# A change to a kernel

A Trainium2 kernel in raw Bass. Each change is traced through the code before it is run; then its result is given, and at the end why.

## The inputs

From the reference program:

~~~python
kernel_name = 'mk_cond_seq_d2_seqx_r4_29cc88'
~~~

The reference program's inputs, by name, type and shape:

~~~text
x: float32 [2, 1024, 288]
cond_1152: float32 [2, 288]
L0_cond_P: float32 [288, 64]
L0_cond_W: float32 [2016, 288]
L0_cond_b: float32 [2016]
L1_cond_qkv_w: float32 [288, 864]
L1_cond_qkv_b: float32 [864]
L1_cond_proj_w: float32 [288, 288]
L1_cond_proj_b: float32 [288]
L1_cond_fc1_w: float32 [288, 1152]
L1_cond_fc1_b: float32 [1152]
L1_cond_fc2_w: float32 [1152, 288]
L1_cond_fc2_b: float32 [288]
L1_cond_ada_w: float32 [288, 1728]
L1_cond_ada_b: float32 [1728]
~~~

## The kernel

This version passes the check below. Parts that the changes do not touch are left out, as marked.

~~~python
from contextlib import ExitStack
import concourse.bass as bass
from concourse import mybir
F32 = mybir.dt.float32
F16 = mybir.dt.float16
ALU = mybir.AluOpType
ACT = mybir.ActivationFunctionType
AX = mybir.AxisListType
B, T, D = 2, 1024, 288
R = 64
H, DH = 16, 18
MLP = 4 * D
P = 128
NT = B * T // P
CH = 512
NCH = B * T // CH
TPC = CH // P
BLK = ((0, 128), (128, 128), (256, 32))
NF = MLP // P
NSKEW = R * (R - 1) // 2
WTILES = 16
WROWS = NSKEW // WTILES
SQUARINGS = 16
FINE = 64.0
EPS = 1e-6
def build(nc, x, c, pmat, wskew, bskew, qkv_w, qkv_b, proj_w, proj_b, fc1_w, fc1_b, fc2_w, fc2_b, ada_w, ada_b, out):
    with ExitStack() as ctx:
        def sb(name, shape, dt=F32):
            return ctx.enter_context(nc.sbuf_tensor(name, shape, dt))
        def sem(name):
            return ctx.enter_context(nc.semaphore(name))
        psum = ctx.enter_context(nc.psum_tensor("psum", [P, 8, 512], F32))
        bank = [psum[:, i, :] for i in range(8)]
        X = sb("X", [P, NT, D])
        big = sb("big", [P, 22528])
        WL = big[0:WROWS, 0:WTILES * D].rearrange("p (t n) -> p t n", t=WTILES)
        o = WTILES * D
        ZT = big[:, 0:T]
        ROT = big[:, T:T + D]
        AD = big[:, T + D:T + 3 * D].rearrange("p (g n) -> p g n", g=2)
        ADA = big[:, o:o + 18 * D].rearrange("p (b n) -> p b n", b=3)
        o += 18 * D
        SWP = big[:, o:o + 3 * D].rearrange("p (b n) -> p b n", b=3)
# ... lines 44 to 46 left out
        SCB = big[0:WROWS, o:o + 2 * D].rearrange("p (b n) -> p b n", b=B)
        o += 6 * D
        SB2 = big[0:1, o:o + D]
        assert o + D <= 22528 - 3 * B * T
        XT = big[:, 22528 - 3 * B * T:22528].rearrange("p (b t) -> p b t", b=3)
        stage = sb("stage", [P, 18 * D])
        SWQ = stage[:, 0:9 * D].rearrange("p (b n) -> p b n", b=3)
        SW2 = stage[:, 9 * D:18 * D].rearrange("p (b n) -> p b n", b=NF)
        JUNK = stage[0:WROWS, 11 * D:15 * D].rearrange("p (a n) -> p a n", a=4)
        WQ = sb("WQ", [P, 5, 3 * D], F16)
        WP = sb("WP", [P, 5, D], F16)
# ... lines 58 to 60 left out
        GATE = sb("GATE", [P, 2, B, D])
        MOD = sb("MOD", [P, 4, 3, B])
        ident = sb("ident", [P, P])
        ones = sb("ones", [P, P])
        scratch = sb("scratch", [P, 9320])
        used = [0]
        def part(rows, *dims):
            n = 1
            for d in dims:
                n *= d
            a = scratch[0:rows, used[0]:used[0] + n]
            used[0] += n
            if len(dims) == 2:
                a = a.rearrange("p (a b) -> p a b", a=dims[0])
            if len(dims) == 3:
                a = a.rearrange("p (a b c) -> p a b c", a=dims[0], b=dims[1])
            return a
        VR = part(WROWS, 2, B, WTILES)
        BR = part(WROWS, WTILES)
        ADAB = part(1, 6 * D)
        SC32 = part(P, 3, 32)
        below = part(R, R)
        lowrow = sb("lowrow", [P, 1])
        TWO = part(P, P)
        II = part(P, P)
        PS = part(P, 3, R)
        PT2 = part(P, D)
        CT = part(P, 3, B)
        SC = part(P, 3, 3, B)
        G = part(R, 2 * R)
        A = part(R, R)
        RI = part(R, R)
        SG = part(R, R)
        RHO = part(R, R)
        ROWS = part(R, 4, R)
        CG = part(R, R)
        CA = part(R, R)
        RA = part(R, R)
        DJ = part(R, 2, R)
        dg = part(R, 8)
        V2 = part(P, R)
        UP = part(R, B, R)
        NEGI = part(R, R)
        XX = part(P, 2 * R)
        YY = part(P, 2, 2 * R)
        T1 = part(P, R)
        NTs = part(P, R)
        ST = sb("ST", [P, 2, 8, NT])
        MV = sb("MV", [P, 2, NT, 2])
        BN = sb("BN", [P, 2, 6])
        FOUR = sb("FOUR", [1, P], F16)
        SELV = sb("SELV", [P, DH], F16)
        MX = sb("MX", [P, NCH, 64])
        MR = sb("MR", [P, NCH, 64], F16)
        RD = sb("RD", [P, 2, 16])
        o = 0
        DX = D + 64
        XN = scratch[:, o:o + 2 * TPC * DX].rearrange("p (a t n) -> p a t n", a=2, t=TPC)
        o += 2 * TPC * DX
        T32 = scratch[:, o:o + 2 * CH].rearrange("p (a n) -> p a n", a=2)
        VG = scratch[:, o:o + 2 * CH].rearrange("p (a g d) -> p a g d", a=2, g=16)
        o += 2 * CH
        OT = [scratch[:, o + a_ * 5 * CH // 2:o + a_ * 5 * CH // 2 + CH] for a_ in range(2)]
        HT = scratch[:, o:o + 5 * CH].bitcast(F16).rearrange("p (a s n) -> p a s n", a=2, s=5)
        o += 5 * CH
        QS = scratch[:, o:o + 4 * CH].bitcast(F16).rearrange("p (a s n) -> p a s n", a=4, s=2)
        assert o + 4 * CH <= 9320
        QKT = [big[:, 14336:22528].bitcast(F16).rearrange("p (w c) -> p w c", w=2),
               big[:, 0:8192].bitcast(F16).rearrange("p (w c) -> p w c", w=2)]
        VT = big[:, 8192:12288].bitcast(F16)
        E = big[:, 12288:12288 + 3 * CH].rearrange("p (a n) -> p a n", a=3)
        CST = big[:, 12288 + 3 * CH:14336].bitcast(F16)
        MASKQ, MASKK = CST[0:8, 0:CH], CST[0:9, CH:2 * CH]
        AO = stage[:, 0:NT * D].rearrange("p (b a e c d) -> p b a e c d", b=B, a=8, e=2, c=8)
        GT = [big[:, 0:NF * CH].bitcast(F16).rearrange("p (s f n) -> p s f n", s=2, f=NF),
              big[:, NF * CH:2 * NF * CH].bitcast(F16).rearrange("p (s f n) -> p s f n", s=2, f=NF)]
        G32 = big[:, 2 * NF * CH:2 * NF * CH + 2 * CH].rearrange("p (a n) -> p a n", a=2)
        YT = big[:, 2 * (NF + 1) * CH:2 * (NF + 1) * CH + 6 * D].rearrange("p (a n) -> p a n", a=6)
        vd = nc.dram_tensor("skew_entries", [B, NSKEW], F32, kind="Internal").ap()
        qkd = nc.dram_tensor("qkv_halves", [2, NCH, 3 * D, CH], F16, kind="Internal").ap()
        in_p, in_c, in_w, in_br, in_ada, in_adab = (sem(n) for n in ("in_p", "in_c", "in_w", "in_br", "in_ada", "in_adab"))
        in_wq, in_wp, in_w1, in_w2 = (sem(n) for n in ("in_wq", "in_wp", "in_w1", "in_w2"))
        in_x = [sem(f"in_x{i}") for i in range(NCH)]
# ... lines 144 to 175 left out
        s_ready, exp_done = sem("s_ready"), sem("exp_done")
        vg_psum, vg_ready, pv_ready, o_sum, o_norm = (sem(n) for n in ("vg_psum", "vg_ready", "pv_ready", "o_sum", "o_norm"))
        proj_ready, proj_mul, x_mid = sem("proj_ready"), sem("proj_mul"), sem("x_mid")
        fc1_ready, gelu_sb, g_high, g_low = sem("fc1_ready"), sem("gelu_sb"), sem("g_high"), sem("g_low")
        fc2_ready, y_mul, y_ready = sem("fc2_ready"), sem("y_mul"), sem("y_ready")
        y_out = [sem(f"y_out{i}") for i in range(6)]
        xn_main = sem("xn_main")
        vg_clear, ot_ready, o_turned = sem("vg_clear"), sem("ot_ready"), sem("o_turned")
        PIV = [bank[0], bank[1]]
        AROW = [bank[2], bank[5]]
        FILL = [bank[3], bank[4]]
        EXPM = bank[6]
        MISC = bank[7]
        SPREAD = [MISC, EXPM]
        work = ["P'", (0, 0), (0, 1), (0, 2), (2, 0), (2, 1), (2, 2), (1, 0), (0, 3), (1, 1), (1, 2), (3, 0), (3, 1), (3, 2),
                "ada 0", "ada 1", (1, 3), "mod"]
        ADA_ROWS = ((0, 1, 3, 4), (2, 5))
        FG = len(work)
        NFILL = FG + 4
        XDONE = [work.index((i + 2, 2)) + 1 for i in range(2)]
        pieces = []
        for n, w in enumerate(work):
            pieces += [(n, p_) for p_ in range({"P'": 2, "mod": 1}.get(w, 4 if w[0] == "a" else 6 if w[1] == 3 else 4))]
        last_piece = {n: i for i, (n, _) in enumerate(pieces)}
        FIRST = 4
        PER = 2
        ROWS_AT = 4
        V_AT = 6
        V_PER = 2
        EXP_AT = 43
        NEXP = 3 + SQUARINGS
        LAG = 2
        assert FIRST + len(pieces) // PER < R + LAG and EXP_AT + NEXP + 2 < R + LAG
        TURN1_AT = 4
        TURN_AT = 2
        def modulated(n):
            return n if n < NCH else n - NCH
        TRB = [bank[0], bank[1]]
        QB = [bank[2], bank[5], bank[6]]
        MXB, SB, VB, PO, OB = [bank[3], bank[4]], [bank[0], bank[1]], bank[2], [bank[5], bank[6]], bank[7]
        FB = [bank[2], bank[3], bank[4]]
        YB = [bank[5], bank[6]]
        PARTS = ((0, 0, P), (1, 1, P), (2, 0, P), (3, 1, P), (0, 2, P), (1, 3, P), (4, 4, 98))
        MT = [(126 * m, min(126, 3 * D - 126 * m)) for m in range(7)]
        NQ = len(MT)
        UNITS = 16 * NCH
        QSCALE = 8.0
        MROW = 16.0
        MASK = (240.0, -60000.0)
        HALVES = 3 * DH
        MROWS = HALVES + 8
        LEAD = 32
        AHEAD = (2, 2, 2, 2, 2, 3, 3)
        assert sum(AHEAD) == 16 and len(AHEAD) == NQ and LEAD == 2 * 16
        NORMS = [(0, TPC * n, TPC) for n in range(NCH)] + [(1, 8 * b, 8) for b in range(B)]
        BEHIND = 2
        def operand(n, w, u, g, rows):
            r = R * (n % 2)
            return QKT[n // 2][r:r + rows, w, 4 * u + g:4 * u + g + 64 * P - 63:64]
        block = ctx.enter_context(nc.Block())
        @block.sync
        def _(sp):
            for b, (r0, n) in enumerate(BLK):
                sp.dma_start(PS[0:n, b, :], pmat[r0:r0 + n, :]).then_inc(in_p, 16)
            sp.wait_ge(ct_clear, 1)
            for b, (r0, n) in enumerate(BLK):
                sp.dma_start(CT[0:n, b, :], c[:, r0:r0 + n].rearrange("b p -> p b"), allow_slow_non_contiguous=True).then_inc(in_c, 16)
            sp.dma_start(WL, wskew.rearrange("(p t) n -> p t n", p=WROWS)).then_inc(in_w, 16)
            for i in (0, 2, 1, 3):
                b, a = divmod(TPC * i, 8)
                sp.dma_start(X[:, TPC * i:TPC * i + TPC, :], x[b].rearrange("(p a) d -> p a d", a=8)[:, a:a + TPC, :]).then_inc(in_x[i], 16)
            sp.dma_start(BR, bskew.rearrange("(p t) -> p t", p=WROWS)).then_inc(in_br, 16)
            def staged(w, bias, dst, s_):
                sp.dma_start(dst[:, 0:2, :], w[0:2 * P, :].rearrange("(b p) n -> p b n", p=P)).then_inc(s_, 16)
                for g in range(3):
                    sp.dma_start(dst[32 * g:32 * g + 32, 2, :], w[2 * P:D, :]).then_inc(s_, 16)
                for g in range(2):
                    sp.dma_start(dst[96 + g:97 + g, 2, :], bias.rearrange("(a n) -> a n", a=1)).then_inc(s_, 16)
            staged(qkv_w, qkv_b, SWQ, in_wq)
            sp.dma_start(ADAB[:, :], ada_b.rearrange("(a n) -> a n", a=1)).then_inc(in_adab, 16)
            for b, (r0, n) in enumerate(BLK):
                sp.dma_start(ADA[0:n, b, :], ada_w[r0:r0 + n, :]).then_inc(in_ada, 16)
            sp.wait_ge(v_all, 1)
            sp.dma_start(vd.rearrange("b (p t) -> p b t", p=WROWS), VR[:, 1]).then_inc(v_out_done, 16)
            sp.wait_ge(v_out_done, 16)
            sp.wait_ge(up_clear, 1)
            for i in range(R - 1):
                at = i * (2 * R - 1 - i) // 2
                sp.dma_start(UP[i:i + 1, :, i + 1:R], vd[:, at:at + R - 1 - i].unsqueeze(0),
                             allow_slow_non_contiguous=True).then_inc(up_in, 16)
            sp.dma_start(SW2, fc2_w.rearrange("(b p) n -> p b n", p=P)).then_inc(in_w2, 16)
            sp.dma_start(SB2[:, :], fc2_b.rearrange("(a n) -> a n", a=1)).then_inc(in_w2, 16)
            staged(proj_w, proj_b, SWP, in_wp)
            staged(fc1_w, fc1_b, SW1, in_w1)
            def halves_out(n):
                for m, (f0, k) in enumerate(MT):
                    idx = NQ * n + m
                    sp.wait_ge(qk_low, idx + 1)
                    sp.dma_start(qkd[:, n, f0:f0 + k, :].rearrange("c f n -> f c n"), QS[0:k, idx % 4, :, :]).then_inc(qk_out[idx % 4], 16)
                for j in range(4):
                    sp.wait_ge(qk_out[j], 16 * len(range(j, NQ * (n + 1), 4)))
            def rows_in(dst, r, n, half, w, s_):
                sp.dma_start(dst[r:r + DH, :].rearrange("p (h c) -> p h c", h=H),
                             qkd[half, n, D * w:D * w + D, :].rearrange("(h d) c -> d h c", h=H)).then_inc(s_, 16)
            def qk_rows(n):
                for w, halves in ((0, (0, 1, 0)), (1, (0, 0, 1))):
                    for c_, half in enumerate(halves):
                        rows_in(QKT[n // 2][:, w, :], R * (n % 2) + DH * c_, n, half, w, qk_in[n])
            def v_rows(n):
                for half in range(2):
                    rows_in(VT, R * (n % 2) + DH * half, n, half, 2, v_in[n])
            def const_rows(n):
                r = R * (n % 2) + HALVES
                for w, k, src in ((0, 8, MASKQ), (1, 9, MASKK)):
                    sp.dma_start(QKT[n // 2][r:r + k, w, :].rearrange("p (h c) -> p h c", h=H),
                                 src.unsqueeze(1).broadcast_to([k, H, CH])).then_inc(att_rows[n // 2], 16)
            def max_row(n):
                sp.wait_ge(mx_half, n + 1)
                r = R * (n % 2) + MROWS
                sp.dma_start(QKT[n // 2][r:r + 1, 0, :].rearrange("p (j u) -> p j u", j=P), MR[:, n, :]).then_inc(max_in[n], 16)
            sp.wait_ge(att_const, 1)
            sp.wait_ge(fill_done, FG)
            const_rows(0)
            const_rows(1)
# ... lines 300 to 326 left out
        def _(pool):
            steps = [0]
            def chain(ins):
                steps[0] += 1
                ins.then_inc(pool_step, 1)
                pool.wait_ge(pool_step, steps[0])
# ... lines 333 to 337 left out
            chain(pool.affine_select(out=below[:, :], in_=below[:, :], compare_op=ALU.is_gt, fill=0.0, base=0,
                                     pattern=[[-1, R]], channel_multiplier=1))
            chain(pool.memset(SC32[:, :, :], 0.0))
            chain(pool.memset(ones[:, :], 1.0))
            pool.tensor_copy(G[:, R:2 * R], ident[0:R, 0:R]).then_inc(consts, 1)
            pool.wait_ge(consts, 1)
# ... lines 344 to 377 left out
            for dst, value, keep in ((MASKQ, MASK[0], ALU.is_equal), (MASKK[0:8], MASK[1], ALU.not_equal)):
                chain(pool.memset(dst, value))
                sel = pool.affine_select(out=dst.rearrange("p (m c) -> p m c", m=8), in_=dst.rearrange("p (m c) -> p m c", m=8),
                                         compare_op=keep, fill=0.0, base=0, pattern=[[-1, 8], [0, 64]], channel_multiplier=1)
                chain(sel) if dst is MASKQ else sel.then_inc(att_const, 1)
            for t in range(NT):
                pool.wait_ge(proj_mul, t + 1)
                pool.tensor_tensor(X[:, t, :], X[:, t, :], YT[:, t % 6, :], ALU.add).then_inc(x_mid, 1)
        @block.tensor
        def _(pe):
            pe.wait_ge(consts, 1)
            pe.wait_ge(in_p, 48)
            for b, (r0, n) in enumerate(BLK):
                mm = pe.matmul(MISC[0:R, 0:R], PS[0:n, b, :], PS[0:n, b, :], start=(b == 0), stop=(b == 2))
            mm.then_inc(gram, 1)
            def filler(n, p_):
                f = FILL[n % 2]
                if p_ == 0 and n >= 2:
                    pe.wait_ge(fill_done, n - 1)
                if work[n] == "P'":
                    for b, (r0, k) in enumerate(BLK):
                        mm = pe.matmul(f[R * p_:R * p_ + R, r0:r0 + k], PS[0:k, b, :], ident[0:k, 0:k], start=True, stop=True)
                elif work[n] == "mod":
                    pe.wait_ge(fill_done, work.index("ada 0") + 1)
                    for b, (r0, k) in enumerate(BLK):
                        mm = pe.transpose(f[0:k, P * b:P * b + P], AD[:, 0, r0:r0 + k], ident[:, :])
                elif work[n][0] == "a":
                    if p_ == 0:
                        pe.wait_ge(in_ada, 48)
                        pe.wait_ge(in_adab, 16)
                        pe.wait_ge(silu, 1)
                    for j, v in enumerate(ADA_ROWS[int(work[n][-1])]):
                        o_, cols = f[32 * j:32 * j + 32, 0:D], slice(D * v, D * v + D)
                        if p_ < 3:
                            k = BLK[p_][1]
                            mm = pe.matmul(o_, SC32[0:k, p_, :], ADA[0:k, p_, cols], start=(p_ == 0), stop=False)
                        else:
                            mm = pe.matmul(o_, ones[0:1, 0:32], ADAB[:, cols], start=False, stop=True)
                elif work[n][1] < 3:
                    i, b = work[n]
                    if b == 0 and p_ == 0:
                        pe.wait_ge(in_x[i], 16)
                    r0, k = BLK[b]
                    mm = pe.transpose(f[0:k, P * p_:P * p_ + P], X[:, TPC * i + p_, r0:r0 + k], ident[:, :])
                else:
                    i = work[n][0]
                    if p_ == 0:
                        pe.wait_ge(fill_done, XDONE[i])
                    half, b = divmod(p_, 3)
                    r0, k = BLK[b]
                    for h in range(2):
                        c0 = CH * (i + 2 * h) + CH // 2 * half
                        mm = pe.matmul(f[R * h:R * h + R, CH // 2 * half:CH // 2 * (half + 1)], PS[0:k, b, :],
                                       XT[0:k, b, c0:c0 + CH // 2], start=(b == 0), stop=(b == 2))
                if pieces[last_piece[n]] == (n, p_):
                    mm.then_inc(fill_ready, 1)
            def gate(n):
                f = MISC
                pe.wait_ge(fill_done, n)
                g, b = divmod(n - FG, 2)
                row = 32 * g + b
                pe.matmul(f[:, 0:D], ident[0:R, row:row + 1].broadcast_to([R, P]), AD[0:R, 1, :], start=True, stop=True).then_inc(fill_ready, 1)
            def skew_matrix():
                pe.wait_ge(consts, 2)
                pe.wait_ge(up_in, 16 * (R - 1))
                for b in range(B):
                    o_ = EXPM[R * b:R * b + R, 0:R]
                    pe.matmul(o_, ident[0:R, 0:R], UP[:, b, :], start=True, stop=False)
                    mm = pe.matmul(o_, UP[:, b, :], NEGI[:, :], start=False, stop=True)
                mm.then_inc(skew_psum, 1)
            def exp_step(n):
                if n == 0:
                    pe.wait_ge(skew_ready, 2)
                pe.wait_ge(exp_sb, n + 1)
                src = YY[:, n % 2, :]
                for h in range(2):
                    cols = slice(R * h, R * h + R)
                    for b in range(B):
                        g = slice(R * b, R * b + R)
                        lhs = (XX if n < 3 else src)[g, R - R * h:2 * R - R * h]
                        mm = pe.matmul(EXPM[g, cols], lhs, src[g, cols], start=True, stop=True)
                mm.then_inc(exp_psum, 1)
            for k in range(R + LAG):
                if k < R:
# ... lines 462 to 464 left out
                    pe.matmul(PIV[k % 2][0:R, k:R + k + 1], ident[0:R, k:k + 1].broadcast_to([R, R]), G[:, k:R + k + 1],
                              start=True, stop=True).then_inc(piv_row, 1)
                own = pieces[max(0, PER * (k - FIRST)):max(0, PER * (k - FIRST + 1))]
                if 0 <= k - EXP_AT - 3 < NEXP:
                    exp_step(k - EXP_AT - 3)
                for n, p_ in own[:1]:
                    filler(n, p_)
                j = k - LAG
                if 0 <= j < R - 1:
                    one = ident[0:R, j:j + 1].broadcast_to([R, R])
                    pe.wait_ge(row_ready, j + 1)
                    pe.matmul(AROW[j % 2][0:R, j:R], one, ROWS[:, j % 4, j:R], start=True, stop=False)
                    pe.wait_ge(a_new, j + 1)
                    pe.matmul(AROW[j % 2][0:R, j:R], NEGI[:, j:j + 1].broadcast_to([R, R]), A[:, j:R], start=False, stop=False)
                    pe.wait_ge(a_sign, j + 1)
                    pe.matmul(AROW[j % 2][0:R, j:R], SG[:, j:j + 1].broadcast_to([R, R]), A[:, j:R],
                              start=False, stop=True).then_inc(a_row, 1)
                for n, p_ in own[1:]:
                    filler(n, p_)
                if k == ROWS_AT:
                    pe.wait_ge(silu, 1)
                    for b in range(B):
                        for kb, (r0, n) in enumerate(BLK):
                            mm = pe.matmul(SPREAD[b][:, r0:r0 + n], SC32[0:n, kb, b:b + 1].broadcast_to([n, P]), ident[0:n, 0:n],
                                           start=True, stop=True)
                        mm.then_inc(row_psum, 1)
                if k == EXP_AT:
# ... lines 492 to 495 left out
            for b in range(B):
                g = slice(R * b, R * b + R)
                mm = pe.matmul(EXPM[g, 0:R], last[g, R:2 * R], V2[g, :], start=True, stop=True)
            mm.then_inc(rot_psum, 1)
            pe.wait_ge(rot_sb, 1)
            for b in range(B):
                g = slice(R * b, R * b + R)
                mm = pe.matmul(MISC[g, 0:R], T1[g, :], V2[g, :], start=True, stop=True)
            mm.then_inc(rot_psum, 1)
            pe.wait_ge(rot_sb, 2)
            for b in range(B):
                g = slice(R * b, R * b + R)
                mm = pe.matmul(PIV[0][g, 0:D], NTs[g, :], PT2[g, :], start=True, stop=True)
            mm.then_inc(rot_psum, 1)
            pe.wait_ge(rot_sb, 3)
            pe.wait_ge(fill_done, FG)
            def delta(t):
                if t >= 2:
                    pe.wait_ge(x_rot, t - 1)
                b, a = divmod(t, 8)
                g = slice(R * b, R * b + R)
                pe.matmul(FILL[t % 2][:, 0:D], ZT[g, P * a:P * a + P], ROT[g, :], start=True, stop=True).then_inc(delta_ready, 1)
            def turn(n):
                attended = NCH <= n < 2 * NCH
                if attended:
                    pe.wait_ge(o_norm, 8 * ((n - NCH) // 2 + 1))
                else:
                    pe.wait_ge(xn_ready, modulated(n) + 1)
                for b, (r0, k) in enumerate(BLK):
                    idx = 3 * n + b
                    if idx >= 2:
                        pe.wait_ge(split_done if NCH <= (idx - 2) // 3 < 2 * NCH else cast_done, idx - 1)
                    f = TRB[idx % 2]
                    for j in range(TPC):
                        cols = slice(P * j, P * j + P)
                        rows = 96 if b == 2 else P
                        if not attended:
                            mm = pe.transpose(f[0:rows, cols], XN[:, n % 2, j, r0:r0 + rows], ident[:, :])
                            continue
                        at = D * (TPC * (n - NCH) + j) + r0
                        if b < 2:
                            mm = pe.transpose(f[:, cols], stage[:, at:at + P], ident[:, :])
                        else:
                            for g in range(3):
                                mm = pe.matmul(f[32 * g:32 * g + 32, cols], stage[:, at:at + 32], ident[:, :], start=True, stop=True)
                    mm.then_inc(tr_ready, 1)
            def maxima(s_):
                n, u = divmod(s_, 16)
                if u == 0:
                    pe.wait_ge(qk_in[n], 96)
# ... lines 546 to 550 left out
                for g in range(4):
                    mm = pe.matmul(MXB[s_ % 2][:, P * g:P * g + P], operand(n, 0, u, g, MROWS), operand(n, 1, u, g, MROWS),
                                   start=True, stop=True)
                mm.then_inc(mx_ready, 1)
            def qkv(n):
# ... lines 556 to 558 left out
                    pe.wait_ge(ht_ones, 2)
                for m, (f0, k) in enumerate(MT):
                    if m == TURN_AT and n + 1 < NCH:
                        turn(n + 1)
                    idx = NQ * n + m
                    if idx >= 3:
                        pe.wait_ge(qk_low, idx - 2)
                    for p_, (a_, w_, r) in enumerate(PARTS):
                        mm = pe.matmul(QB[idx % 3][0:k, :], WQ[0:r, w_, f0:f0 + k], HT[0:r, n % 2, a_, :], start=(p_ == 0), stop=(p_ == 6))
                    mm.then_inc(qk_ready, 1)
                    for s_ in range(AHEAD[m] if n >= 2 else 0):
                        maxima(16 * (n - 2) + sum(AHEAD[:m]) + s_)
                    if m < TPC and n + 2 < NCH:
                        delta(TPC * (n + 2) + m)
                    if n == 0 and m >= NQ - 4:
                        gate(FG + m - (NQ - 4))
            for t in range(TPC + 2):
                delta(t)
            turn(0)
            for t in range(TPC + 2, 2 * TPC):
                delta(t)
            for n in range(NCH):
                qkv(n)
            def scores(s_):
                n, u = divmod(s_, 16)
                if u == 0:
                    pe.wait_ge(max_in[n], 16)
                if s_ >= 2:
                    pe.wait_ge(exp_done, s_ - 1)
                for g in range(4):
                    mm = pe.matmul(SB[s_ % 2][:, P * g:P * g + P], operand(n, 1, u, g, MROWS + 1), operand(n, 0, u, g, MROWS + 1),
                                   start=True, stop=True)
                mm.then_inc(s_ready, 1)
            def v_groups(w):
                n, q = divmod(w, 4)
                r = R * (n % 2)
                if q == 0:
                    pe.wait_ge(v_in[n], 32)
                if w:
                    pe.wait_ge(vg_ready, w)
                for g in range(16):
                    mm = pe.matmul(VB[:, DH * g:DH * g + DH], VT[r:r + 2 * DH, 16 * q + g:16 * q + g + 64 * P - 63:64], SELV[r:r + 2 * DH, :],
                                   start=True, stop=True)
                mm.then_inc(vg_psum, 1)
            def values(s_):
                w, q = divmod(s_, 4)
                pe.wait_ge(exp_done, s_ + 1)
                if q == 0:
                    pe.wait_ge(vg_ready, w + 1)
                    if w >= 2:
                        pe.wait_ge(ot_ready, w - 1)
                for g in range(4):
                    mm = pe.matmul(PO[w % 2][32 * g:32 * g + 32, P * q:P * q + P], VG[:, w % 2, 4 * q + g, :],
                                   E[:, s_ % 3, P * g:P * g + P], start=True, stop=True)
                mm.then_inc(pv_ready, 1)
            def turn_values(w):
                pe.wait_ge(ot_ready, w + 1)
                if w:
                    pe.wait_ge(o_norm, w)
                for q in range(4):
                    mm = pe.transpose(OB[:, P * q:P * q + P], OT[w % 2][:, P * q:P * q + P], ident[:, :])
                mm.then_inc(o_turned, 1)
            pe.wait_ge(cast_done, 3 * NCH)
            pe.wait_ge(qk_low, NQ * NCH)
            v_groups(0)
            for s_ in range(LEAD, UNITS + LEAD + 4):
# ... lines 625 to 629 left out
                if 0 <= st - BEHIND < UNITS:
                    values(st - BEHIND)
                    if st % 4 == 2 and st // 4 + 1 < UNITS // 4:
                        v_groups(st // 4 + 1)
                if st >= 7 and st % 4 == 3:
                    turn_values(st // 4 - 1)
            def project(n):
                pe.wait_ge(split_done, 3 * n + 3)
                if n == NCH:
                    pe.wait_ge(weights, 4)
                for j in range(TPC):
                    t = TPC * (n - NCH) + j
                    if t >= 3:
                        pe.wait_ge(proj_mul, t - 2)
                    for p_, (a_, w_, r) in enumerate(PARTS):
                        mm = pe.matmul(QB[t % 3][:, 0:D], HT[0:r, n % 2, a_, P * j:P * j + P], WP[0:r, w_, :], start=(p_ == 0), stop=(p_ == 6))
                    mm.then_inc(proj_ready, 1)
            turn(NCH)
# ... lines 648 to 652 left out
            def fc1(n):
# ... lines 654 to 656 left out
                for m in range(NF):
                    if m == TURN1_AT and n + 1 < 3 * NCH:
                        turn(n + 1)
                    idx = NF * (n - 2 * NCH) + m
                    if idx >= 3:
                        pe.wait_ge(gelu_sb, idx - 2)
                    for p_, (a_, w_, r) in enumerate(PARTS):
                        mm = pe.matmul(FB[idx % 3], W1[0:r, w_, P * m:P * m + P], HT[0:r, n % 2, a_, :], start=(p_ == 0), stop=(p_ == 6))
                    mm.then_inc(fc1_ready, 1)
            def fc2(n):
# ... lines 667 to 671 left out
                for j in range(TPC):
                    t = TPC * c_ + j
                    if t >= 2:
                        pe.wait_ge(y_mul, t - 1)
                    cols = slice(P * j, P * j + P)
                    for half in range(2):
                        pe.matmul(YB[t % 2][:, 0:D], FOUR[:, :], B2[:, half, :], start=(half == 0), stop=False)
                    for f in range(NF):
                        for a_, w_ in ((0, 0), (1, 0), (0, 1)):
                            mm = pe.matmul(YB[t % 2][:, 0:D], g[:, a_, f, cols], W2[:, w_, f, :], start=False, stop=(f == NF - 1 and w_ == 1))
                    mm.then_inc(fc2_ready, 1)
            for n in range(2 * NCH, 3 * NCH):
                fc1(n)
                if n > 2 * NCH:
                    fc2(n - 1)
            fc2(3 * NCH - 1)
        @block.scalar
        def _(act):
            act.wait_ge(in_c, 48)
            act.activation(SC[:, 0], CT[:, :, :], ACT.Exp, scale=-1.0).then_inc(silu_e, 1)
            def fill_out(n):
                act.wait_ge(fill_ready, n + 1)
                f = FILL[n % 2] if n < FG else MISC
                if n >= FG:
                    g, b = divmod(n - FG, 2)
                    cp = act.mul(GATE[:, g, b, :], f[:, 0:D], 1.0 / (FINE * FINE))
                elif work[n] == "P'":
                    cp = act.copy(PT2[:, :], f[:, 0:D])
                elif work[n] == "mod":
                    act.wait_ge(consts, 2)
                    fv = f[:, 0:3 * P].rearrange("p (m v b) -> p v m b", m=3, v=4)[:, :, :, 0:B]
                    for q in range(2):
                        cp = act.activation(MOD[:, q:4:2, 0:2, :], fv[:, q:4:2, 0:2, :], ACT.Copy, scale=FINE, bias=FINE * q)
                        for rep in range(3):
                            cp = act.activation(MOD[32 * rep:32 * rep + 32, q:4:2, 2, :], fv[0:32, q:4:2, 2, :], ACT.Copy, scale=FINE, bias=FINE * q)
                            if rep < 2 or q == 0:
                                cp.then_inc(mod_part, 1)
                elif work[n][0] == "a":
                    g = int(work[n][-1])
                    rows = 32 * len(ADA_ROWS[g])
                    cp = act.copy(AD[0:rows, g, :], f[0:rows, 0:D])
                else:
                    i, b = work[n]
                    if b < 3:
                        k = BLK[b][1]
                        cp = act.copy(XT[0:k, b, CH * i:CH * i + CH], f[0:k, :])
                    else:
                        act.wait_ge(v_all, 1)
                        cp = act.copy(ZT[:, CH * i:CH * i + CH], f[:, :])
                cp.then_inc(fill_done, 1)
            for k in range(R + LAG + 1):
                if k < R - 1:
# ... lines 724 to 729 left out
                    act.activation(ROWS[:, k % 4, k:R], PIV[k % 2][0:R, k:R], ACT.Copy, scale=RHO[:, k:k + 1]).then_inc(row_ready, 1)
                for n, i in last_piece.items():
                    if FIRST + i // PER == k - 1:
                        fill_out(n)
                if k == ROWS_AT:
                    for b in range(B):
# ... lines 736 to 743 left out
            def norm_root(q):
                l, t0, k = NORMS[q]
                act.wait_ge(stats, q + 1)
                act.activation(ST[:, l, 1, t0:t0 + k], ST[:, l, 0, t0:t0 + k], ACT.Sqrt).then_inc(root2, 1)
            def turn_out(n, l):
                if 2 <= n < NCH:
                    act.wait_ge(qk_ready, NQ * (n - 1))
                elif n < NCH + 2 and l is None:
                    act.wait_ge(o_turned, UNITS // 4)
                elif NCH < n < 2 * NCH + 2:
                    act.wait_ge(proj_ready, TPC * (n - NCH - 1))
                elif n >= 2 * NCH + 2:
                    act.wait_ge(fc1_ready, NF * (n - 2 * NCH - 1))
                for b in range(3):
                    idx = 3 * n + b
                    act.wait_ge(tr_ready, idx + 1)
                    rows = 96 if b == 2 else P
                    batch = (n % NCH) // 2
                    src, high = TRB[idx % 2][0:rows, :], HT[0:rows, n % 2, 4 if b == 2 else b, :]
                    if l == 0:
                        src = src.rearrange("p (a m v) -> p a m v", a=TPC, m=8)
                        high = high.rearrange("p (m a v) -> p a m v", a=TPC, m=8)
                    if l is None:
                        act.mul(high, src, FINE).then_inc(cast_done, 1)
                        continue
                    if idx >= 2:
                        act.wait_ge(split_done, idx - 1)
                    full = T32[0:rows, idx % 2, :]
                    if l == 0:
                        full = full.rearrange("p (m a v) -> p a m v", a=TPC, m=8)
                    for dst, s_ in ((full, t32_ready), (high, cast_done)):
                        act.activation(dst, src, ACT.Identity, scale=MOD[0:rows, 2 * l + 1, b, batch:batch + 1],
                                       bias=MOD[0:rows, 2 * l, b, batch:batch + 1]).then_inc(s_, 1)
            def qkv_out(n):
                for m, (f0, k) in enumerate(MT):
                    if m == TURN_AT and n + 1 < NCH:
                        turn_out(n + 1, 0)
                    idx = NQ * n + m
                    act.wait_ge(qk_ready, idx + 1)
                    if idx >= 4:
                        act.wait_ge(qk_out[idx % 4], 16 * (idx // 4))
                    act.mul(QS[0:k, idx % 4, 0, :], QB[idx % 3][0:k, :], QSCALE / (FINE * FINE)).then_inc(qk_high, 1)
                    if n == 0 and m >= NQ - 4:
                        fill_out(FG + m - (NQ - 4))
            norm_root(0)
            turn_out(0, 0)
            norm_root(1)
            for n in range(NCH):
                qkv_out(n)
                if n + 2 < NCH:
                    norm_root(n + 2)
            def exponentials(s_):
                act.wait_ge(s_ready, s_ + 1)
                if s_ >= 3:
                    act.wait_ge(pv_ready, s_ - 2)
                act.activation(E[:, s_ % 3, :], SB[s_ % 2], ACT.Exp, scale=DH ** -0.5 / (QSCALE * QSCALE)).then_inc(exp_done, 1)
            def v_out(w):
                act.wait_ge(vg_psum, w + 1)
                if w == 0:
                    act.wait_ge(vg_clear, 2)
                if w >= 2:
                    act.wait_ge(pv_ready, 4 * w - 4)
                act.mul(VG[:, w % 2, :, 0:DH], VB[:, 0:16 * DH].rearrange("p (g d) -> p g d", g=16), 1.0 / QSCALE).then_inc(vg_ready, 1)
            def values_out(w):
                act.wait_ge(pv_ready, 4 * w + 4)
                if w >= 2:
                    act.wait_ge(o_turned, w - 1)
                act.copy(OT[w % 2], PO[w % 2]).then_inc(ot_ready, 1)
            v_out(0)
            for st in range(UNITS + 4):
                if st < UNITS:
                    exponentials(st)
                if st >= BEHIND and st % 4 == 2 and st // 4 + 1 < UNITS // 4:
                    v_out(st // 4 + 1)
                if st >= 6 and st % 4 == 2:
                    values_out((st - 6) // 4)
            turn_out(NCH, None)
# ... lines 821 to 826 left out
            def gelu(n):
                for m in range(NF):
                    if m == TURN1_AT and n + 1 < 3 * NCH:
                        turn_out(n + 1, 1)
                    idx = NF * (n - 2 * NCH) + m
                    act.wait_ge(fc1_ready, idx + 1)
                    if idx >= 2:
                        act.wait_ge(g_low, idx - 1)
                    act.activation(G32[:, idx % 2, :], FB[idx % 3], ACT.Gelu, scale=1.0 / (FINE * FINE)).then_inc(gelu_sb, 1)
# ... lines 836 to 838 left out
        def _(dve):
            dve.wait_ge(gram, 1)
            dve.wait_ge(consts, 1)
            dve.tensor_copy(G[:, 0:R], MISC[0:R, 0:R]).then_inc(g_new, 1)
            dve.tensor_copy(A[:, :], PS[0:R, 0, :]).then_inc(a_new, 1)
            dve.wait_ge(g_new, 1)
            dve.wait_ge(a_new, 1)
            def silu_cond():
                dve.wait_ge(silu_e, 1)
                dve.tensor_scalar(SC[:, 1], SC[:, 0], 1.0, None, ALU.add).then_inc(silu_e, 1)
                dve.wait_ge(silu_e, 2)
                dve.reciprocal(SC[:, 2], SC[:, 1]).then_inc(silu_e, 1)
                dve.wait_ge(silu_e, 3)
                dve.tensor_tensor(SC32[:, :, 0:B], SC[:, 2], CT[:, :, :], ALU.mult).then_inc(silu, 1)
            def skew_entries(t):
                if t == 0:
                    dve.wait_ge(in_w, 16)
                    dve.wait_ge(rows_sb, 2)
                for b in range(B):
                    n = B * t + b
                    if n >= 4:
                        dve.wait_ge(v_sum, n - 3)
                    dve.tensor_tensor_reduce(JUNK[:, n % 4, :], WL[:, t, :], SCB[:, b, :], 1.0, 0.0, ALU.mult, ALU.add,
                                             VR[:, 0, b, t:t + 1]).then_inc(v_sum, 1)
            def sign(j):
                dve.scalar_tensor_tensor(out=SG[:, j:j + 1], in0=A[:, j:j + 1], scalar=0.0, in1=TWO[0:R, j:j + 1],
                                         op0=ALU.is_ge, op1=ALU.mult).then_inc(a_sign, 1)
# ... lines 866 to 929 left out
            dve.wait_ge(rot_psum, 2)
            dve.tensor_copy(NTs[:, :], MISC[:, 0:R]).then_inc(rot_sb, 1)
            dve.wait_ge(rot_psum, 3)
            dve.tensor_copy(ROT[:, :], PIV[0][:, 0:D]).then_inc(rot_sb, 1)
            def stat(l, t):
                idx = NT * l + t
                if t >= 2 or l:
                    dve.wait_ge(bn_s, 2 * idx - 2)
                dve.bn_stats(BN[:, t % 2, :], X[:, t, :]).then_inc(bn_s, 1)
                dve.wait_ge(bn_s, 2 * idx + 1)
                dve.bn_aggr(MV[:, l, t, :], BN[:, t % 2, :]).then_inc(bn_s, 1)
# ... lines 941 to 957 left out
            def source(n, l):
                if n >= 2:
                    dve.wait_ge(tr_ready, 3 * n - 3)
                for j in range(TPC):
                    t = TPC * (n % NCH) + j
                    dve.tensor_scalar(XN[:, n % 2, j, 0:D], X[:, t, :], MV[:, l, t, 0:1], ST[:, l, 6, t:t + 1],
                                      ALU.subtract, ALU.mult).then_inc(xn_main, 1)
                dve.wait_ge(xn_main, TPC * (modulated(n) + 1))
                dve.tensor_copy(XN[:, n % 2, :, D:DX].rearrange("p t (a c) -> p t a c", a=2),
                                XN[:, n % 2, :, D - 32:D].unsqueeze(2).broadcast_to([P, TPC, 2, 32])).then_inc(xn_ready, 1)
# ... lines 968 to 980 left out
            def maximum(s_):
                n, u = divmod(s_, 16)
                dve.wait_ge(mx_ready, s_ + 1)
                dve.tensor_reduce(MX[:, n, 4 * u:4 * u + 4], MXB[s_ % 2].rearrange("p (g c) -> p g c", g=4), AX.X, ALU.max,
                                  negate=True).then_inc(mx_used, 1)
                if u == 15:
                    dve.wait_ge(mx_used, s_ + 1)
                    dve.tensor_scalar(MR[:, n, :], MX[:, n, :], 1.0 / MROW, None, ALU.mult).then_inc(mx_half, 1)
            def ones_rows(n):
                for a_ in range(2):
                    dve.memset(HT[96:P, a_, 4, :], FINE).then_inc(ht_ones, 1)
                dve.wait_ge(ht_ones, 2 * n + 2)
            def rotated(t):
                dve.wait_ge(delta_ready, t + 1)
                dve.tensor_tensor(X[:, t, :], FILL[t % 2][:, 0:D], X[:, t, :], ALU.add).then_inc(x_rot, 1)
                if t >= 1:
                    dve.wait_ge(x_rot, t)
                    if t % TPC:
                        stat(0, t - 1)
                if t % TPC == TPC - 1:
                    dve.wait_ge(x_rot, t + 1)
                    stat(0, t)
            for t in range(TPC):
                rotated(t)
            norm_scales(0)
            dve.wait_ge(fill_done, FG)
            source(0, 0)
            for t in range(TPC, TPC + 2):
# ... lines 1009 to 1090 left out
            def result(n):
                for j in range(TPC):
                    t = TPC * (n - 2 * NCH) + j
                    dve.wait_ge(fc2_ready, t + 1)
                    if t >= 6:
                        dve.wait_ge(y_out[t % 6], 16 * (t // 6))
                    dve.tensor_tensor(YT[:, t % 6, :], YB[t % 2][:, 0:D], GATE[:, 1, t // 8, :], ALU.mult).then_inc(y_mul, 1)
                    dve.wait_ge(y_mul, t + 1)
                    dve.tensor_tensor(YT[:, t % 6, :], YT[:, t % 6, :], X[:, t, :], ALU.add).then_inc(y_ready, 1)
# ... lines 1100 to 1106 left out
_INS = ["x", "cond_1152", "L0_cond_P", "L0_cond_W", "L0_cond_b", "L1_cond_qkv_w", "L1_cond_qkv_b", "L1_cond_proj_w",
        "L1_cond_proj_b", "L1_cond_fc1_w", "L1_cond_fc1_b", "L1_cond_fc2_w", "L1_cond_fc2_b", "L1_cond_ada_w", "L1_cond_ada_b"]
def kernel(**inputs):
# ... lines 1110 to 1115 left out
    for name in _INS:
        a = _np.ascontiguousarray(inputs[name])
        arrays[f"in_{name}_dram"] = a
        args.append(nc.dram_tensor(f"in_{name}_dram", a.shape, _mybir.dt.from_np(a.dtype), kind="ExternalInput").ap())
    args.append(nc.dram_tensor("out_0_dram", (2, 1024, 288), _mybir.dt.float32, kind="ExternalOutput").ap())
# ... lines 1121 to 1124 left out
~~~

## The check

Each version is built for the chip and then run in the instruction-level simulator with its race detector on. The run must end, and the outputs must be finite and agree with the reference within bounds. A version can fail by a data race, a semaphore race, a deadlock, NaN or inf, wrong values, a read of memory that it has not written, or a refusal by the build. The simulator fills memory that was never written with NaN and refuses most reads of bytes that still belong to an earlier tile. The race detector takes semaphore waits and drains, with what follows from them, as order. Queue order serves between TensorE's matmuls and transposes, except in the row-tile case below; on another engine it does not order a compute instruction's write after an earlier compute instruction's read, whatever the distance. It also counts as data races, when nothing orders them, two engines on one PSUM bank and 32-partition quadrant, reads included; two matmuls from different row tiles of one tiling mode into one bank and quadrant; and two Pool instructions in which different Q7 cores both read or both write the same 16 partitions, the cores being counted from each operand's start partition. A wait on an engine's compute instruction covers its earlier compute instructions. Most reads of SBUF or PSUM bytes last written under another tensor's name are refused, padding included.

## Change 1, to the kernel above

~~~diff
--- before.py
+++ after.py
@@ -78,7 +78,6 @@
         VR = part(WROWS, 2, B, WTILES)
         BR = part(WROWS, WTILES)
         ADAB = part(1, 6 * D)
-        SC32 = part(P, 3, 32)
         below = part(R, R)
         lowrow = sb("lowrow", [P, 1])
         TWO = part(P, P)
@@ -105,6 +104,10 @@
         YY = part(P, 2, 2 * R)
         T1 = part(P, R)
         NTs = part(P, R)
+        o = 4 * 2112
+        assert used[0] <= o
+        GATEB = scratch[0:1, o:o + 2 * D].rearrange("p (g n) -> p g n", g=2)
+        SC32 = scratch[:, o + 2 * D:o + 2 * D + 96].rearrange("p (b n) -> p b n", b=3)
         ST = sb("ST", [P, 2, 8, NT])
         MV = sb("MV", [P, 2, NT, 2])
         BN = sb("BN", [P, 2, 6])
@@ -124,7 +127,7 @@
         HT = scratch[:, o:o + 5 * CH].bitcast(F16).rearrange("p (a s n) -> p a s n", a=2, s=5)
         o += 5 * CH
         QS = scratch[:, o:o + 4 * CH].bitcast(F16).rearrange("p (a s n) -> p a s n", a=4, s=2)
-        assert o + 4 * CH <= 9320
+        assert o + 4 * CH <= 4 * 2112
         QKT = [big[:, 14336:22528].bitcast(F16).rearrange("p (w c) -> p w c", w=2),
                big[:, 0:8192].bitcast(F16).rearrange("p (w c) -> p w c", w=2)]
         VT = big[:, 8192:12288].bitcast(F16)
@@ -188,13 +191,14 @@
         MISC = bank[7]
         SPREAD = [MISC, EXPM]
         work = ["P'", (0, 0), (0, 1), (0, 2), (2, 0), (2, 1), (2, 2), (1, 0), (0, 3), (1, 1), (1, 2), (3, 0), (3, 1), (3, 2),
-                "ada 0", "ada 1", (1, 3), "mod"]
+                "ada 0", (1, 3), "mod"]
         ADA_ROWS = ((0, 1, 3, 4), (2, 5))
         FG = len(work)
-        NFILL = FG + 4
+        work.append("ada 1")
+        NFILL = FG + 5
         XDONE = [work.index((i + 2, 2)) + 1 for i in range(2)]
         pieces = []
-        for n, w in enumerate(work):
+        for n, w in enumerate(work[:FG]):
             pieces += [(n, p_) for p_ in range({"P'": 2, "mod": 1}.get(w, 4 if w[0] == "a" else 6 if w[1] == 3 else 4))]
         last_piece = {n: i for i, (n, _) in enumerate(pieces)}
         FIRST = 4
@@ -253,6 +257,7 @@
                     sp.dma_start(dst[96 + g:97 + g, 2, :], bias.rearrange("(a n) -> a n", a=1)).then_inc(s_, 16)
             staged(qkv_w, qkv_b, SWQ, in_wq)
             sp.dma_start(ADAB[:, :], ada_b.rearrange("(a n) -> a n", a=1)).then_inc(in_adab, 16)
+            sp.dma_start(GATEB[:, :, :], ada_b.rearrange("(a g v n) -> a g v n", a=1, g=2, v=3)[:, :, 2, :]).then_inc(in_adab, 16)
             for b, (r0, n) in enumerate(BLK):
                 sp.dma_start(ADA[0:n, b, :], ada_w[r0:r0 + n, :]).then_inc(in_ada, 16)
             sp.wait_ge(v_all, 1)
@@ -391,7 +396,7 @@
                 mm = pe.matmul(MISC[0:R, 0:R], PS[0:n, b, :], PS[0:n, b, :], start=(b == 0), stop=(b == 2))
             mm.then_inc(gram, 1)
             def filler(n, p_):
-                f = FILL[n % 2]
+                f = FILL[n % 2] if n < FG else MISC
                 if p_ == 0 and n >= 2:
                     pe.wait_ge(fill_done, n - 1)
                 if work[n] == "P'":
@@ -404,7 +409,7 @@
                 elif work[n][0] == "a":
                     if p_ == 0:
                         pe.wait_ge(in_ada, 48)
-                        pe.wait_ge(in_adab, 16)
+                        pe.wait_ge(in_adab, 32)
                         pe.wait_ge(silu, 1)
                     for j, v in enumerate(ADA_ROWS[int(work[n][-1])]):
                         o_, cols = f[32 * j:32 * j + 32, 0:D], slice(D * v, D * v + D)
@@ -412,7 +417,8 @@
                             k = BLK[p_][1]
                             mm = pe.matmul(o_, SC32[0:k, p_, :], ADA[0:k, p_, cols], start=(p_ == 0), stop=False)
                         else:
-                            mm = pe.matmul(o_, ones[0:1, 0:32], ADAB[:, cols], start=False, stop=True)
+                            bias = GATEB[:, j, :] if n == FG else ADAB[:, cols]
+                            mm = pe.matmul(o_, ones[0:1, 0:32], bias, start=False, stop=True)
                 elif work[n][1] < 3:
                     i, b = work[n]
                     if b == 0 and p_ == 0:
@@ -429,12 +435,12 @@
                         c0 = CH * (i + 2 * h) + CH // 2 * half
                         mm = pe.matmul(f[R * h:R * h + R, CH // 2 * half:CH // 2 * (half + 1)], PS[0:k, b, :],
                                        XT[0:k, b, c0:c0 + CH // 2], start=(b == 0), stop=(b == 2))
-                if pieces[last_piece[n]] == (n, p_):
+                if (n, p_) == (FG, 3) or n < FG and pieces[last_piece[n]] == (n, p_):
                     mm.then_inc(fill_ready, 1)
             def gate(n):
                 f = MISC
                 pe.wait_ge(fill_done, n)
-                g, b = divmod(n - FG, 2)
+                g, b = divmod(n - FG - 1, 2)
                 row = 32 * g + b
                 pe.matmul(f[:, 0:D], ident[0:R, row:row + 1].broadcast_to([R, P]), AD[0:R, 1, :], start=True, stop=True).then_inc(fill_ready, 1)
             def skew_matrix():
@@ -571,9 +577,11 @@
                     if m < TPC and n + 2 < NCH:
                         delta(TPC * (n + 2) + m)
                     if n == 0 and m >= NQ - 4:
-                        gate(FG + m - (NQ - 4))
+                        gate(FG + 1 + m - (NQ - 4))
             for t in range(TPC + 2):
                 delta(t)
+            for p_ in range(4):
+                filler(FG, p_)
             turn(0)
             for t in range(TPC + 2, 2 * TPC):
                 delta(t)
@@ -692,8 +700,8 @@
             def fill_out(n):
                 act.wait_ge(fill_ready, n + 1)
                 f = FILL[n % 2] if n < FG else MISC
-                if n >= FG:
-                    g, b = divmod(n - FG, 2)
+                if n > FG:
+                    g, b = divmod(n - FG - 1, 2)
                     cp = act.mul(GATE[:, g, b, :], f[:, 0:D], 1.0 / (FINE * FINE))
                 elif work[n] == "P'":
                     cp = act.copy(PT2[:, :], f[:, 0:D])
@@ -784,9 +792,10 @@
                         act.wait_ge(qk_out[idx % 4], 16 * (idx // 4))
                     act.mul(QS[0:k, idx % 4, 0, :], QB[idx % 3][0:k, :], QSCALE / (FINE * FINE)).then_inc(qk_high, 1)
                     if n == 0 and m >= NQ - 4:
-                        fill_out(FG + m - (NQ - 4))
+                        fill_out(FG + 1 + m - (NQ - 4))
             norm_root(0)
             turn_out(0, 0)
+            fill_out(FG)
             norm_root(1)
             for n in range(NCH):
                 qkv_out(n)
~~~

### Trace

1. Hunks in order.
 - `SC32` leaves the packed parts. Every later part moves down 96 words.
 - `o = 4 * 2112`: `GATEB` takes scratch words 8448..9024 on row 0, and `SC32` takes 9024..9120.
 - The `QS` assert tightens from 9320 to 8448.
 - `work` loses "ada 1", so FG goes from 18 to 17. "ada 1" is appended at index 17, NFILL = FG + 5, and `pieces` runs over `work[:FG]`.
 - SP gains a DMA `ada_b` -> `GATEB` on `in_adab`.
 - `filler` uses MISC (bank 7) for n = FG, waits `in_adab` 32, takes the bias from `GATEB`, and has a new `fill_ready` condition.
 - `gate` and `fill_out` use `n - FG - 1`, and their calls use `FG + 1 + ...`.
 - PE runs `filler(FG, 0..3)` between delta(5) and `turn(0)`. ACT runs `fill_out(FG)` after `turn_out(0, 0)`.

2. Space in scratch. The parts sum as VR 64, BR 80, ADAB 1808, below 1872, TWO 2000, II 2128, PS 2320, PT2 2608, CT 2614, SC 2632, G 2760, and on through XX 3984, YY 4240, T1 4304, NTs 4368. So `assert used[0] <= o` holds. The overlay is XN 0..2816, T32 to 3840, HT to 6400, QS to 8448, so `o + 4 * CH <= 4 * 2112` holds with equality. `SC32` ends at 9120 of 9320. `o` is reset by `o = 0` afterwards. No printed overlay touches words above 8448.

3. Does the 96-word shift put a live part under a new overlay writer? XN slot 0 (0..1408) covers VR, BR and part of ADAB. DVE writes it after `dve.wait_ge(fill_done, FG)`. The fillers up to 16 are the last readers of PS and ADAB, and all are consumed by then. G now lies wholly in XN slot 1, NEGI straddles T32/HT, and UP is in T32. Their PE readers precede the rot matmuls, whose results DVE copies with `rot_sb` before any rotated(t). ACT writes T32 and HT only after `tr_ready`, which follows all of that on PE. No shifted part is live.

4. ADAB is now overwritten by XN slot 0 while "ada 1" is still to come. Does the late filler read it? `bias = GATEB[:, j, :] if n == FG else ADAB[:, cols]` takes the other copy. The DMA view "(a g v n)" with g=2, v=3 has n = 288, and index 2 selects chunks 2 and 5. ADA_ROWS[1] is (2, 5), so j = 0 and 1 match. The operands `ones[0:1, 0:32]` and `GATEB[:, j, :]` are both one partition at partition 0, fp32, with 32 and 288 columns, which is legal.

5. `in_adab`: two DMAs add 16 each, and the wait is for 32, the full total. The Trainium skill's DMA page says only the full increment shows that data has landed, and that a smaller value on a shared semaphore may be misleading. Ada 0 and ada 1 both wait for the sum, so neither bias is read early.

6. `SC32` bytes: Pool's memset precedes `consts`. DVE waits `consts` 1 before its write of `SC32[:, :, 0:B]`, and PE waits `silu`. The late filler reads 0:k of the same view. Nothing overwrites 9024..9120 in between, whereas the old place lay under XN. Initialised and alive.

7. Piece schedule. P' takes 0-1, six transposes 2-25, (1,0) 26-29, (0,3) 30-35, then (1,1), (1,2), (3,0..2) up to 55, ada 0 56-59, (1,3) 60-65, mod 66. On PE, (1,3) opens at k = 34 and waits XDONE[1] = 14 and `fill_done` 14. That is (3,2), whose last piece 55 falls at k = 31 and is drained by ACT at k = 32. Mod at k = 37 waits 15, which is ada 0, issued by PE at k = 33 and drained by ACT at k = 34. No wait points forward. The banks alternate: ada 0 FILL[0], (1,3) FILL[1], mod FILL[0], each guarded by `n - 1`. `fill_out` for mod waits `consts` 2 at ACT k = 38 instead of 40. The source of that second increment is left out, and nothing printed ties it to this part of the loop.

8. `fill_ready` condition: `(n, p_) == (FG, 3) or n < FG and ...` short-circuits, so `last_piece[17]` is never looked up. Counts: fillers 0..16 give 17. The late filler gives 18, and ACT `fill_out(17)` waits 18 and raises `fill_done` to 18. `gate(18)` waits `fill_done` 18, and `fill_out(18)` waits 19. The last is `gate(21)` with `fill_done` 22 = NFILL. The gate index n - FG - 1 runs 0..3, so g, b = (0,0), (0,1), (1,0), (1,1), rows 0, 1, 32, 33. AD group 1 holds v2 at rows 0..31 and v5 at 32..63. Right values.

9. `fill_out(17)`: n > FG is false and work[17] is "ada 1", so the copy is `AD[0:64, 1, :]` from MISC rows 0..63, both written by the filler. `f` is MISC on both engines.

10. Could bank 7 collide? Earlier users are gram (DVE), SPREAD (ACT) and the second rot product (DVE copy to NTs, `rot_sb` 2). PE has waited `rot_sb` 3 and `fill_done` FG before the deltas, which covers all three reads. ACT's copy waits `fill_ready` 18, and gate(18) waits `fill_done` 18. Accumulation groups j = 0 and j = 1 interleave in bank 7 but sit in quadrants 0 and 1. The Trainium skill's PSUM page says `first_mm` clears per bank and written quadrant, so neither clears the other. All row positions start at partition 0.

11. ADA is now read later. Who writes big 4608..9792? QKT[1] covers 0..8192 and VT 8192..12288. SP's `wait_ge(fill_done, FG)` is followed by const_rows(0) and (1), both into QKT[0] at 14336 and up, clear of ADA. const_rows(2) sits in left-out lines. Its rows 54..63 cover the AD columns that the gates read, and the gates come after the late filler in PE order, so the ordering already needed for those gates covers ADA as well. `v_rows` reads `qkd` after the qkv halves, so after qkv matmuls that follow the filler on PE. `SWP` begins at 9792, beside ADA and not in it.

12. AD group 1 (big 1600..1888) is written after mod has read group 0. ZT and ROT end at 1312, so the running deltas do not touch it. WL was finished at `v_all`, which ACT waited for at (0,3).

13. Deadlock across the new positions: PE's late filler needs only counts already passed (`fill_done` 16, inputs, silu). ACT's `turn_out(0, 0)` needs PE's turn(0), which follows the filler on PE without waiting for `fill_out(17)`. ACT then finds `fill_ready` 18 already posted. PE first needs `fill_done` 18 in gate(18) at m = 3 of qkv(0), and by then ACT has passed `fill_out(17)`. No cycle.

14. Weighing: no fault found. The riskiest new access is the late read of ADA and `SC32` after `fill_done` FG has released the overlays. The line placing `SC32` at `o + 2 * D` closes one half, and SP's const_rows(0)/(1) going to QKT[0] closes the other as far as printed. The remaining doubt is the left-out waits that use FG or NFILL. The forecast is a pass.

Verdict before the run: it passes the check (chance of passing: 88 in 100).

### Result

The version passed the check.

## Why change 1 passed

A near version failed with a data race:

~~~text
RaceCondition: Single-core race (core 0)
WRITE(scratch) without proper synchronization with prior op READ(scratch) which is PE instruction #458, but this WRITE is only synchronized with PE instructions through #449.
Prior Instruction I-1298 :  PE Matmult out=[dt.float32@psum_set+3584:[[4096, 32], [1, 288]]] in=[dt.float32@scratch_set+656:[[9320, 1], [1, 288]], dt.float32@ones_set:[[128, 1], [1, 32]]] start_tensor_calc=False stop_tensor_calc=True tile_size=(32, 32) tile_position=(0, 0) 
[cut]
~~~

From that version to this one:

~~~diff
--- before.py
+++ after.py
@@ -79,5 +79,4 @@
         BR = part(WROWS, WTILES)
         ADAB = part(1, 6 * D)
-        SC32 = part(P, 3, 32)
         below = part(R, R)
         lowrow = sb("lowrow", [P, 1])
@@ -106,4 +105,8 @@
         T1 = part(P, R)
         NTs = part(P, R)
+        o = 4 * 2112
+        assert used[0] <= o
+        GATEB = scratch[0:1, o:o + 2 * D].rearrange("p (g n) -> p g n", g=2)
+        SC32 = scratch[:, o + 2 * D:o + 2 * D + 96].rearrange("p (b n) -> p b n", b=3)
         ST = sb("ST", [P, 2, 8, NT])
         MV = sb("MV", [P, 2, NT, 2])
@@ -125,5 +128,5 @@
         o += 5 * CH
         QS = scratch[:, o:o + 4 * CH].bitcast(F16).rearrange("p (a s n) -> p a s n", a=4, s=2)
-        assert o + 4 * CH <= 9320
+        assert o + 4 * CH <= 4 * 2112
         QKT = [big[:, 14336:22528].bitcast(F16).rearrange("p (w c) -> p w c", w=2),
                big[:, 0:8192].bitcast(F16).rearrange("p (w c) -> p w c", w=2)]
@@ -255,4 +258,5 @@
             staged(qkv_w, qkv_b, SWQ, in_wq)
             sp.dma_start(ADAB[:, :], ada_b.rearrange("(a n) -> a n", a=1)).then_inc(in_adab, 16)
+            sp.dma_start(GATEB[:, :, :], ada_b.rearrange("(a g v n) -> a g v n", a=1, g=2, v=3)[:, :, 2, :]).then_inc(in_adab, 16)
             for b, (r0, n) in enumerate(BLK):
                 sp.dma_start(ADA[0:n, b, :], ada_w[r0:r0 + n, :]).then_inc(in_ada, 16)
@@ -406,5 +410,5 @@
                     if p_ == 0:
                         pe.wait_ge(in_ada, 48)
-                        pe.wait_ge(in_adab, 16)
+                        pe.wait_ge(in_adab, 32)
                         pe.wait_ge(silu, 1)
                     for j, v in enumerate(ADA_ROWS[int(work[n][-1])]):
@@ -414,5 +418,6 @@
                             mm = pe.matmul(o_, SC32[0:k, p_, :], ADA[0:k, p_, cols], start=(p_ == 0), stop=False)
                         else:
-                            mm = pe.matmul(o_, ones[0:1, 0:32], ADAB[:, cols], start=False, stop=True)
+                            bias = GATEB[:, j, :] if n == FG else ADAB[:, cols]
+                            mm = pe.matmul(o_, ones[0:1, 0:32], bias, start=False, stop=True)
                 elif work[n][1] < 3:
                     i, b = work[n]
~~~

The easiest break is the bias of the late "ada 1". `source(0, 0)` waits `dve.wait_ge(fill_done, FG)`, and with FG = 17 that no longer covers "ada 1". It then writes XN slot 0, scratch words 0 to 1407, over words 80 to 1407 of ADAB (which spans 80 to 1807). The line that keeps this right is `bias = GATEB[:, j, :] if n == FG else ADAB[:, cols]`. GATEB begins at word 8448, where QS, the last overlay, ends. `in_adab` 32 covers both bias loads.

The near version read `ADAB[:, cols]` there. Its message shows the prior read at word 656 = 80 + 2·288, which is chunk 2 (j = 0), into PSUM offset 3584 = 7·512, which is MISC. The writer is cut off. It is likely one of DVE's XN writes in `source(0, 0)`: slices 1 and 2 span words 352 to 1055. `rotated(3)` waits for `delta(3)`, which fits #449. Two deltas and six filler matmuls then precede the bias read, which gives #458.

SC32's old words, 1808 to 1903, lay under XN slot 1. Placing it at `o + 2 * D` takes it out from under the overlay, but the message does not show that this was needed. Slot 1 is first written for tiles 4 to 7, whose scales (`NORMS[1]`) need tile 7 and so `delta(7)`, which PE issues after the late filler.

The deciding rule comes from the message and the stated check: a write over bytes that another engine reads needs a wait covering that read.

On a chip. No chip run of this version is shown, and a pass in the simulator leaves that open.

The trace in hindsight. The forecast was right. Step 4 decided it: it found XN slot 0 over ADAB while "ada 1" was still to come, and closed that with GATEB. Step 6 placed SC32 outside XN, where its old place lay. Step 14 overstates this when it says that the `SC32` line closes half of the risk, since the writes of XN slot 1 already follow `delta(7)` and with it the late filler.

One detail is false. Step 11's "Its rows 54..63" should read 54 to 61: `const_rows(2)` starts at row 54 and writes 8 rows for w = 0, the half of `QKT[1]` that holds the AD columns; its 9 rows for w = 1 lie in the other half. The argument does not depend on it. The part sums, piece numbers, banks and semaphore counts agree on recount.

Step 11 on `const_rows(2)` and step 7 on the second `consts` increment rested on left-out lines. The pass settles both for the simulator only.

To carry over. When work is moved past the wait that released its operands' memory to overlays, compare each operand's words with every overlay writer that wait lets go. Here the bias row needed a place outside the overlays; the stationary operand's old place lay under one too, but the writes there come after a later PE result.
